# A change to a kernel

A Trainium2 kernel in raw Bass. Each change is traced through the code before it is run; then its result is given, and at the end why.

## The kernel

This version passes the check below.

~~~python
from contextlib import ExitStack
import concourse.bass as bass
from concourse import mybir
F32 = mybir.dt.float32
F32R = mybir.dt.float32r
F16 = mybir.dt.float16
I32 = mybir.dt.int32
ALU = mybir.AluOpType
ACT = mybir.ActivationFunctionType
P = 128
HOT_TABLE = 1000
HOT_ROWS = 8
MAX_HOT = 8
DVE, SCALAR = 0, 1
def dlrm_tower(nc, dense, ids, tables, w1, b1, w2, b2, w3, y):
    B, D = dense.shape
    NF = len(tables)
    FEATS = NF + 1
    PAIRS = FEATS * NF // 2
    H1, H2 = w2.shape
    TILES = B // P
    UNITS = TILES // 2
    UNIT = 2 * P
    assert D == P and w1.shape[0] == 2 * D + PAIRS and TILES == 2 * UNITS and UNITS % 2 == 0
    HOT = []
    for f in reversed(range(NF - 1)):
        if len(HOT) < MAX_HOT and f + 1 not in HOT[:1] and tables[f].shape[0] == tables[f + 1].shape[0] == HOT_TABLE:
            HOT = [f, f + 1] + HOT
    COLD = [f for f in range(NF) if f not in HOT]
    NH, NC = len(HOT), len(COLD)
    HOT_P = HOT_TABLE // HOT_ROWS
    HOT_RUNS = NH // 2
    STAGES = 5
    assert NH % 2 == 0 and HOT_P <= P
    turned_features = [0] + [f + 1 for f in COLD]
    slot_of = {f: n for n, f in enumerate(turned_features)}
    cold = []
    for f in turned_features:
        if cold and len(cold[-1]) < 4 and cold[-1][-1] == f - 1:
            cold[-1].append(f)
        else:
            cold.append([f])
    COLD_RUNS = [cold, cold[:-1] + [cold[-1][:1], cold[-1][1:]] if HOT_RUNS % 2 else cold]
    NCOLD = [len(runs) for runs in COLD_RUNS]
    TURNS = sum(NCOLD)
    FIRST = (NCOLD[0] + 1) // 2
    GATHERS = [[f - 1 for run in cold[:FIRST] for f in run if f], [f - 1 for run in cold[FIRST:] for f in run]]
    assert len(cold[-1]) > 1 and (TURNS + HOT_RUNS) % 2 == 0
    SPAN = [slice(fields[0], fields[-1] + 1) for fields in GATHERS]
    PIECES = 8
    CUT = 5
    spaced = [[] for _ in range(PIECES)]
    for n in range(HOT_RUNS):
        spaced[n * PIECES // HOT_RUNS].append(("hot", n))
    for n in range(NCOLD[0]):
        spaced[n].append(("cold", n))
    eager = [[("hot", n) for n in range(HOT_RUNS)] + [("cold", 0)]] + [[("cold", n)] for n in range(1, NCOLD[0])]
    eager += [[]] * (PIECES - len(eager))
    second = [[("cold", n)] if n < NCOLD[1] else [] for n in range(PIECES)]
    assert NCOLD[1] <= PIECES
    def engine_of(kind, run):
        return DVE if kind == "cold" and run % 3 == 0 else SCALAR
    def number(first_unit):
        out, made = {}, [0, 0]
        for slot, plan in enumerate([eager if first_unit else spaced, second]):
            for piece in plan:
                for kind, run in piece:
                    who = engine_of(kind, run)
                    out[slot, kind, run] = (len(out) % 2, who, made[who])
                    made[who] += 1
        return out, made
    NUMBERED = {first: number(first)[0] for first in (True, False)}
    COPIES = number(False)[1]
    def is_first(u):
        return isinstance(u, int) and u == 0
    def plan_of(u, slot):
        return second if slot else eager if is_first(u) else spaced
    ROWS = 32
    GROUP = P // ROWS
    IN_BANK = 4
    GRAMS = 4
    COLS = FEATS - 1
    WIDE = GROUP * COLS
    Q = -(-COLS // GROUP)
    PQ = -(-PAIRS // P)
    K1 = PQ + 1
    M1, M2 = H1 // P, H2 // P
    HUSES = M1 + M2
    assert GRAMS * 2 * IN_BANK * GROUP == P and ROWS >= FEATS and IN_BANK * WIDE <= 512
    with ExitStack() as ctx:
        def sb(name, shape, dt=F32):
            return ctx.enter_context(nc.sbuf_tensor(name, shape, dt))
        def ps(name, shape, dt=F32):
            return ctx.enter_context(nc.psum_tensor(name, shape, dt))
        def sem(name):
            return ctx.enter_context(nc.semaphore(name))
        idx = sb("idx", [P, TILES + 2, NF], I32)
        idx_slot = sb("idx_slot", [P, 2, NF], I32)
        emb = sb("emb", [P, 2, NC + 1, D])
        ident = sb("ident", [P, P])
        xT = sb("xT", [P, 2, P, ROWS])
        denseT = [sb(f"denseT{i}", [P, UNIT]) for i in range(2)]
        held = sb("held", [P, NH, P])
        hot = sb("hot", [HOT_P, NH, 2, HOT_ROWS, D], F32R)
        onehot = [sb(f"onehot{i}", [HOT_P, HOT_ROWS, UNIT], F32R) for i in range(2)]
        row_of = sb("row_of", [HOT_P, HOT_ROWS])
        hot_idx = sb("hot_idx", [P, TILES, NH])
        hot_idxT = sb("hot_idxT", [P, B], F16)
        pick = sb("pick", [P, NH, P], F16)
        with nc.sbuf_tensor("stage", [HOT_P, STAGES, HOT_ROWS * D], F32) as stage:
            pass
        z = [sb(f"z{i}", [P, Q, UNIT]) for i in range(2)]
        z_pack = sb("z_pack", [P, PQ, UNIT])
        z_high = sb("z_high", [P, K1, UNIT], F32R)
        z_low = sb("z_low", [P, K1, UNIT], F32R)
        with nc.sbuf_tensor("wz", [P, K1, H1], F32) as wz:
            pass
        wz_low = sb("wz_low", [P, K1, H1], F32R)
        wz_high = sb("wz_high", [P, K1, H1], F32R)
        with nc.sbuf_tensor("w2s", [P, M1, H2], F32) as w2s:
            pass
        w2_low = sb("w2_low", [P, M1, H2], F32R)
        w2_high = sb("w2_high", [P, M1, H2], F32R)
        w3s = sb("w3s", [P, M2])
        b1s = sb("b1s", [P, M1])
        b2s = sb("b2s", [P, M2])
        with nc.sbuf_tensor("wd2", [P, H1], F32) as wd2, nc.sbuf_tensor("ones", [P, P], F32) as ones:
            pass
        h1_high = sb("h1_high", [P, M1, UNIT], F32R)
        h1_low = sb("h1_low", [P, M1, UNIT], F32R)
        h1 = sb("h1", [P, 2, UNIT])
        h2 = sb("h2", [P, M2, UNIT])
        y_sb = sb("y_sb", [P, TILES])
        t_ps = [ps(f"t_ps{i}", [P, 4, P]) for i in range(2)]
        g_ps = [ps(f"g_ps{i}", [P, 2, 512]) for i in range(2)]
        h_ps = ps("h_ps", [P, 512])
        s_ps = ps("s_ps", [P, 2, UNIT])
        idx_landed = sem("idx_landed")
        dense_landed = [sem(f"dense_landed{s}") for s in range(2)]
        gathered = [[sem(f"gathered{s}_{part}") for part in range(2)] for s in range(2)]
        table_landed = [sem(f"table_landed{s}") for s in range(STAGES)]
        wd_landed = sem("wd_landed")
        bias_landed = sem("bias_landed")
        ones_set = sem("ones_set")
        ident_ready = sem("ident_ready")
        rows_numbered = sem("rows_numbered")
        idx_pad_zero = sem("idx_pad_zero")
        pads_zero = sem("pads_zero")
        hot_idxT_zero = sem("hot_idxT_zero")
        wz_zero = sem("wz_zero")
        wd_summed = sem("wd_summed")
        weights_high = sem("weights_high")
        weights_cut = sem("weights_cut")
        hot_idx_ready = sem("hot_idx_ready")
        hot_idx_turned = sem("hot_idx_turned")
        hot_idxT_ready = sem("hot_idxT_ready")
        pick_ready = sem("pick_ready")
        table_high = sem("table_high")
        table_cut = sem("table_cut")
        idx_copied = sem("idx_copied")
        parts_begun = sem("parts_begun")
        loads_begun = sem("loads_begun")
        turned = sem("turned")
        spread = sem("spread")
        onehot_ready = sem("onehot_ready")
        looked_up = sem("looked_up")
        copied = [sem("copied_dve"), sem("copied_act")]
        held_moved = sem("held_moved")
        dense_high = sem("dense_high")
        dense_cut = sem("dense_cut")
        gram_done = sem("gram_done")
        z_dve = sem("z_dve")
        z_act = sem("z_act")
        z_packed = sem("z_packed")
        z_high_cut = sem("z_high_cut")
        z_cut = sem("z_cut")
        h_done = sem("h_done")
        h_ready = sem("h_ready")
        h_low_cut = sem("h_low_cut")
        y_done = sem("y_done")
        y_copied = sem("y_copied")
        y_stored = sem("y_stored")
        block = ctx.enter_context(nc.Block())
        dense_tiles = dense.rearrange("(p t) d -> p t d", t=TILES)
        PACK, row = [], 0
        for f in range(COLS):
            r0 = row
            while r0 < row + COLS - f:
                r1 = min(row + COLS - f, (r0 // P + 1) * P)
                PACK.append((r0 // P, r0 % P, r0 % P + r1 - r0, f, f + 1 + r0 - row))
                r0 = r1
            row += COLS - f
        @block.sync
        def _(sp):
            sp.dma_start(idx[:, 0:TILES, :], ids.rearrange("(p t) f -> p t f", t=TILES)).then_inc(idx_landed, 16)
            def load_dense(t, slot):
                sp.dma_start(emb[:, slot, 0, :], dense_tiles[:, bass.ds(t, 1), :].rearrange("p o d -> p (o d)")
                             ).then_inc(dense_landed[slot], 16)
            def load_next_dense(u, slot):
                sp.wait_ge(turned, TURNS * u + NCOLD[0] * slot + 1)
                sp.sem_inc(loads_begun, 1)
                load_dense(2 * u + 2 + slot, slot)
            def pack(u, parity):
                sp.wait_ge(z_dve, 2 * GRAMS * (u + 1))
                sp.sem_inc(loads_begun, 1)
                sp.wait_ge(z_act, 2 * GRAMS * (u + 1))
                sp.sem_inc(loads_begun, 1)
                if not is_first(u):
                    sp.wait_ge(z_cut, u)
                    sp.sem_inc(loads_begun, 1)
                for chunk, r0, r1, f, g in PACK:
                    part = ROWS * (f % GROUP) + g
                    sp.dma_start(z_pack[r0:r1, chunk, :], z[parity][part:part + r1 - r0, f // GROUP, :]
                                 ).then_inc(z_packed, 16)
            for h, f in enumerate(HOT):
                if h >= STAGES:
                    sp.wait_ge(table_cut, h - STAGES + 1)
                sp.dma_start(stage[:, h % STAGES, :], tables[f].rearrange("(p k) d -> p (k d)", k=HOT_ROWS)
                             ).then_inc(table_landed[h % STAGES], 16)
                if h == 1:
                    for slot in range(2):
                        load_dense(slot, slot)
            load_next_dense(0, 0)
            load_next_dense(0, 1)
            load_next_dense(1, 0)
            sp.wait_ge(pads_zero, 1)
            pack(0, 0)
            load_next_dense(1, 1)
            with sp.Fori(1, UNITS // 2 - 1) as v:
                for parity in range(2):
                    load_next_dense(2 * v + parity, 0)
                    pack(2 * v + parity - 1, 1 - parity)
                    load_next_dense(2 * v + parity, 1)
            load_next_dense(UNITS - 2, 0)
            pack(UNITS - 3, 1)
            load_next_dense(UNITS - 2, 1)
            pack(UNITS - 2, 0)
            pack(UNITS - 1, 1)
            sp.wait_ge(y_copied, UNITS + 1)
            sp.dma_start(y.rearrange("(p t) o -> p (t o)", t=TILES), y_sb[:]).then_inc(y_stored, 16)
            sp.wait_ge(y_stored, 16)
        @block.gpsimd
        def _(pool):
            pool.memset(ones[:], 1.0).then_inc(ones_set, 1)
            pool.wait_ge(ones_set, 1)
            pool.affine_select(out=ident[:], in_=ones[:], compare_op=ALU.is_equal, fill=0.0, base=0,
                               pattern=[[-1, P]], channel_multiplier=1).then_inc(ident_ready, 1)
            pool.iota(row_of[:], [[1, HOT_ROWS]], base=0, channel_multiplier=HOT_ROWS,
                      allow_small_or_imprecise_dtypes=True).then_inc(rows_numbered, 1)
            with pool.Fori(0, UNITS) as u:
                for slot in range(2):
                    for part in range(2):
                        pool.wait_ge(idx_copied, 4 * u + 2 * slot + part + 1)
                        pool.sem_inc(parts_begun, 1)
                        for f in GATHERS[part]:
                            pool.indirect_dma_start(
                                emb[:, slot, slot_of[f + 1], :], None, tables[f][:, :],
                                bass.IndirectOffsetOnAxis(ap=idx_slot[:, slot, f:f + 1], axis=0)
                            ).then_inc(gathered[slot][part], 16)
        @block.tensor
        def _(pe):
            def spread_indices(u, c):
                if not (is_first(u) and c == 0):
                    pe.wait_ge(onehot_ready, NH * u + 2 * c)
                for n in range(2):
                    last = pe.matmul(s_ps[:, n, :], pick[:, 2 * c + n, :], hot_idxT[:, bass.ds(UNIT * u, UNIT)],
                                     start=True, stop=True)
                last.then_inc(spread, 1)
            def look_up(u, c, bank):
                for n in range(2):
                    h = 2 * c + n
                    if is_first(u):
                        pe.wait_ge(table_cut, h + 1)
                    pe.wait_ge(onehot_ready, NH * u + h + 1)
                    if n == 1 and c + 1 < HOT_RUNS:
                        spread_indices(u, c + 1)
                    out = t_ps[bank][:, 2 * n:2 * n + 2, :].rearrange("d a s -> d (a s)")
                    for part in (1, 0):
                        for k in range(HOT_ROWS):
                            last = pe.matmul(out, hot[:, h, part, k, :], onehot[n][:, k, :],
                                             start=(part == 1 and k == 0), stop=(part == 0 and k == HOT_ROWS - 1))
                    last.then_inc(looked_up, 1)
            def turn(u, slot, run, bank):
                if run == 0:
                    pe.wait_ge(dense_landed[slot], 16 * (u + 1))
                if run in (0, FIRST):
                    part = run // FIRST
                    pe.wait_ge(gathered[slot][part], 16 * len(GATHERS[part]) * (u + 1))
                for n, f in enumerate(COLD_RUNS[slot][run]):
                    last = pe.transpose(t_ps[bank][:, n, :], emb[:, slot, slot_of[f], :], ident[:])
                last.then_inc(turned, 1)
            def fill(u, slot, kind, run):
                bank, _, _ = NUMBERED[is_first(u)][slot, kind, run]
                before = [k for k in NUMBERED[is_first(u)] if NUMBERED[is_first(u)][k][0] == bank]
                at = before.index((slot, kind, run))
                if at:
                    _, who, n = NUMBERED[is_first(u)][before[at - 1]]
                    pe.wait_ge(copied[who], COPIES[who] * u + n + 1)
                elif not is_first(u):
                    was = is_first(u - 1) if isinstance(u, int) else False
                    last = [k for k in NUMBERED[was] if NUMBERED[was][k][0] == bank][-1]
                    _, who, n = NUMBERED[was][last]
                    pe.wait_ge(copied[who], COPIES[who] * (u - 1) + n + 1)
                if kind == "hot":
                    look_up(u, run, bank)
                else:
                    turn(u, slot, run, bank)
            def gram(u, slot, i):
                m = 2 * GRAMS * u + GRAMS * slot + i // 2
                if i == 0:
                    for who in (DVE, SCALAR):
                        n = 1 + max(v[2] for k, v in NUMBERED[False].items() if k[0] <= slot and v[1] == who)
                        pe.wait_ge(copied[who], COPIES[who] * u + n)
                    if slot:
                        pe.wait_ge(held_moved, u + 1)
                if i % 2 == 0 and not (is_first(u) and slot == 0 and i < 4):
                    pe.wait_ge(z_dve, m - 1)
                    pe.wait_ge(z_act, m - 1)
                x = xT[:, slot]
                for n in range(IN_BANK):
                    s0 = GROUP * (IN_BANK * i + n)
                    last = pe.matmul(g_ps[i // 2 % 2][0:P - ROWS + FEATS, i % 2, n * WIDE:(n + 1) * WIDE],
                                     x[:, s0:s0 + GROUP, :].rearrange("d s f -> d (s f)")[:, 0:P - ROWS + FEATS],
                                     x[:, s0:s0 + GROUP, 0:COLS], start=True, stop=True)
                if i % 2 == 1:
                    last.then_inc(gram_done, 1)
            def in_parts(out, w_high, w_low, x_high, x_low, start, stop):
                pe.matmul(out, w_low, x_high, start=start, stop=False)
                pe.matmul(out, w_high, x_low, start=False, stop=False)
                return pe.matmul(out, w_high, x_high, start=False, stop=stop)
            def layers(u, i):
                out = h_ps[:, 0:UNIT]
                if i < M1:
                    if i == 0:
                        pe.wait_ge(y_copied, u + 1)
                        pe.wait_ge(z_cut, u + 1)
                        pe.wait_ge(dense_cut, u + 1)
                    else:
                        pe.wait_ge(h_ready, HUSES * u + i)
                    cols = slice(P * i, P * (i + 1))
                    for q in range(K1):
                        last = in_parts(out, wz_high[:, q, cols], wz_low[:, q, cols], z_high[:, q, :],
                                        z_low[:, q, :], q == 0, q == K1 - 1)
                    last.then_inc(h_done, 1)
                elif i < HUSES:
                    cols = slice(P * (i - M1), P * (i - M1 + 1))
                    pe.wait_ge(h_ready, HUSES * u + i)
                    if i == M1:
                        pe.wait_ge(h_low_cut, M1 * (u + 1) + 2)
                    for k in range(M1):
                        last = in_parts(out, w2_high[:, k, cols], w2_low[:, k, cols], h1_high[:, k, :],
                                        h1_low[:, k, :], k == 0, k == M1 - 1)
                    last.then_inc(h_done, 1)
                elif i == HUSES:
                    pe.wait_ge(h_ready, HUSES * (u + 1))
                    for tile in range(2):
                        for c in range(M2):
                            last = pe.matmul(h_ps[:, tile:tile + 1], h2[:, c, P * tile:P * (tile + 1)],
                                             w3s[:, c:c + 1], start=(c == 0), stop=(c == M2 - 1))
                    last.then_inc(y_done, 1)
            def step(u, slot, new=True, grams=True, done=True, ahead=True):
                for i in range(PIECES):
                    if new:
                        for kind, run in plan_of(u, slot)[i]:
                            fill(u, slot, kind, run)
                    if grams:
                        gram(u if slot else u - 1, 1 - slot, i)
                    if new and ahead and slot and i == 0:
                        spread_indices(u + 1, 0)
                    if slot and done:
                        layers(u - 2, i)
            pe.wait_ge(ident_ready, 1)
            pe.wait_ge(hot_idx_ready, 1)
            for t in range(TILES):
                c = t // 4
                last = pe.transpose(g_ps[c // 2][0:NH, c % 2, P * (t % 4):P * (t % 4 + 1)], hot_idx[:, t, :],
                                    ident[:])
            last.then_inc(hot_idx_turned, 1)
            pe.wait_ge(hot_idxT_ready, 1)
            pe.wait_ge(pick_ready, 1)
            spread_indices(0, 0)
            step(0, 0, grams=False)
            pe.wait_ge(pads_zero, 1)
            step(0, 1, done=False)
            step(1, 0)
            step(1, 1, done=False)
            pe.wait_ge(weights_cut, 2)
            pe.wait_ge(bias_landed, 64)
            with pe.Fori(2, UNITS - 1) as u:
                step(u, 0)
                step(u, 1)
            step(UNITS - 1, 0)
            step(UNITS - 1, 1, ahead=False)
            step(UNITS, 0, new=False)
            step(UNITS, 1, new=False, grams=False)
            step(UNITS + 1, 1, new=False, grams=False)
        def copy_bank(engine, copy, u, parity, slot, kind, run):
            bank, who, _ = NUMBERED[is_first(u)][slot, kind, run]
            if kind == "cold":
                engine.wait_ge(turned, TURNS * u + NCOLD[0] * slot + run + 1)
                runs = COLD_RUNS[slot][run]
                if run == 0:
                    if slot == 0 and not (isinstance(u, int) and u < 2):
                        engine.wait_ge(dense_cut, u - 1)
                    copy(denseT[parity][:, P * slot:P * (slot + 1)], t_ps[bank][:, 0, :])
                copy(xT[:, slot, :, runs[0]:runs[-1] + 1].rearrange("d s f -> d f s"),
                     t_ps[bank][:, 0:len(runs), :]).then_inc(copied[who], 1)
            else:
                engine.wait_ge(looked_up, NH * u + 2 * run + 2)
                f0, f1 = HOT[2 * run] + 1, HOT[2 * run + 1] + 1
                both = t_ps[bank][:].rearrange("d (h a) s -> d h a s", h=2)
                copy(xT[:, 0, :, f0:f1 + 1:f1 - f0].rearrange("d s f -> d f s"), both[:, :, 0, :])
                copy(held[:, 2 * run:2 * run + 2, :], both[:, :, 1, :]).then_inc(copied[who], 1)
        def copy_pairs(engine, copy, u, parity, slot, m, members, done):
            if slot == 0 and m == 0 and not (isinstance(u, int) and u < 2):
                engine.wait_ge(z_packed, 16 * len(PACK) * (u - 1))
            engine.wait_ge(gram_done, 2 * GRAMS * u + GRAMS * slot + m + 1)
            g = g_ps[m % 2][:, :, 0:IN_BANK * WIDE].rearrange("r e (n s c) -> r e n s c", n=IN_BANK, s=GROUP)
            size = 2 * GROUP * IN_BANK
            s0 = P * slot + size * m
            zz = z[parity][:, :, s0:s0 + size].rearrange("r q (e n s) -> r s e n q", e=2, s=GROUP)
            for s in members:
                for j in range(GROUP):
                    nq = -(-(COLS - j) // GROUP)
                    last = copy(zz[ROWS * j:ROWS * j + FEATS, s, :, :, 0:nq],
                                g[ROWS * s:ROWS * s + FEATS, :, :, s, j:j + GROUP * (nq - 1) + 1:GROUP])
            last.then_inc(done, 1)
        @block.vector
        def _(dve):
            dve.memset(idx[:, TILES:, :], 0).then_inc(idx_pad_zero, 1)
            dve.wait_ge(idx_landed, 16)
            for slot in range(2):
                for part in range(2):
                    dve.tensor_copy(idx_slot[:, slot, SPAN[part]], idx[:, slot, SPAN[part]]).then_inc(idx_copied, 1)
            for h, f in enumerate(HOT):
                last = dve.tensor_copy(hot_idx[:, :, h], idx[:, 0:TILES, f])
            last.then_inc(hot_idx_ready, 1)
            dve.memset(hot_idxT[:], 0.0).then_inc(hot_idxT_zero, 1)
            dve.wait_ge(ident_ready, 1)
            for h in range(NH):
                last = dve.tensor_copy(pick[:, h, :], ident[:, h:h + 1].to_broadcast([P, P]))
            last.then_inc(pick_ready, 1)
            dve.memset(wz[:, PQ - 1, :], 0.0).then_inc(wz_zero, 1)
            dve.sem_inc(h_low_cut, 2)
            def one_hot(u, h):
                dve.wait_ge(spread, HOT_RUNS * u + h // 2 + 1)
                if not (is_first(u) and h < 2):
                    dve.wait_ge(looked_up, NH * u + h - 1)
                here = s_ps[0:HOT_P, h % 2, :].unsqueeze(1).to_broadcast([HOT_P, HOT_ROWS, UNIT])
                rows = row_of[:].unsqueeze(2).to_broadcast([HOT_P, HOT_ROWS, UNIT])
                dve.tensor_tensor(onehot[h % 2][:], here, rows, ALU.is_equal).then_inc(onehot_ready, 1)
            def cut_table(h):
                dve.wait_ge(table_high, h + 1)
                part = hot[:, h].rearrange("p a k d -> p a (k d)")
                dve.tensor_tensor(part[:, 1, :], stage[:, h % STAGES, :], part[:, 0, :].bitcast(F32),
                                  ALU.subtract).then_inc(table_cut, 1)
            def cut_dense(u, parity):
                dve.wait_ge(dense_high, u + 1)
                dve.tensor_tensor(z_low[:, PQ, :], denseT[parity][:], z_high[:, PQ, :].bitcast(F32),
                                  ALU.subtract).then_inc(dense_cut, 1)
            def cut_z(u):
                dve.wait_ge(z_high_cut, u + 1)
                dve.tensor_tensor(z_low[:, 0:PQ, :], z_pack[:], z_high[:, 0:PQ, :].bitcast(F32),
                                  ALU.subtract).then_inc(z_cut, 1)
            def step(u, parity, slot, new=True, grams=True, done=True, ahead=True):
                if slot == 0 and done:
                    cut_dense(u - 2, parity)
                for i in range(PIECES):
                    if new:
                        for kind, run in plan_of(u, slot)[i]:
                            if kind == "hot" and run + 1 < HOT_RUNS:
                                one_hot(u, 2 * run + 2)
                                if is_first(u):
                                    one_hot(u, 2 * run + 3)
                        if i and slot == 0 and not is_first(u):
                            for kind, run in plan_of(u, slot)[i - 1]:
                                if kind == "hot" and run + 1 < HOT_RUNS:
                                    one_hot(u, 2 * run + 3)
                        for kind, run in plan_of(u, slot)[i]:
                            if engine_of(kind, run) == DVE:
                                copy_bank(dve, dve.tensor_copy, u, parity, slot, kind, run)
                    if grams and i % 2 == 1:
                        copy_pairs(dve, dve.tensor_copy, u if slot else u - 1, parity if slot else 1 - parity, 1 - slot,
                                   i // 2, (0, 1), z_dve)
                    if new and i in (FIRST - 1, NCOLD[slot] - 1):
                        part = int(i >= FIRST)
                        dve.wait_ge(turned, TURNS * u + NCOLD[0] * slot + i + 1)
                        dve.tensor_copy(idx_slot[:, slot, SPAN[part]], idx[:, bass.ds(2 * u + slot + 2, 1), SPAN[part]]
                                        .rearrange("p o f -> p (o f)")).then_inc(idx_copied, 1)
                    if slot == 0 and done and i == CUT:
                        cut_z(u - 2)
                    if slot and done and i < M1:
                        dve.wait_ge(h_ready, HUSES * (u - 2) + i + 1)
                        dve.tensor_tensor(h1_low[:, i, :], h1[:, i % 2, :], h1_high[:, i, :].bitcast(F32),
                                          ALU.subtract).then_inc(h_low_cut, 1)
                    if new and ahead and slot and i in (2, 4):
                        one_hot(u + 1, i // 2 - 1)
            dve.wait_ge(rows_numbered, 1)
            cut_table(0)
            one_hot(0, 0)
            cut_table(1)
            one_hot(0, 1)
            for h in range(2, NH):
                cut_table(h)
            dve.wait_ge(idx_pad_zero, 1)
            dve.memset(xT[:, :, :, FEATS:ROWS], 0.0)
            dve.wait_ge(table_cut, NH)
            dve.memset(z_pack[:, PQ - 1, :], 0.0).then_inc(pads_zero, 1)
            step(0, 0, 0, grams=False, done=False)
            dve.wait_ge(pads_zero, 1)
            step(0, 0, 1, done=False)
            dve.wait_ge(wd_landed, 64)
            dve.tensor_tensor(wz[:, PQ, :], wz[:, PQ, :], wd2[:], ALU.add).then_inc(wd_summed, 1)
            step(1, 1, 0, done=False)
            dve.wait_ge(weights_high, 2)
            dve.tensor_tensor(wz_low[:], wz[:], wz_high[:].bitcast(F32), ALU.subtract).then_inc(weights_cut, 1)
            dve.tensor_tensor(w2_low[:], w2s[:], w2_high[:].bitcast(F32), ALU.subtract).then_inc(weights_cut, 1)
            step(1, 1, 1, done=False)
            with dve.Fori(1, UNITS // 2 - 1) as v:
                for parity in range(2):
                    step(2 * v + parity, parity, 0)
                    step(2 * v + parity, parity, 1)
            step(UNITS - 2, 0, 0)
            step(UNITS - 2, 0, 1)
            step(UNITS - 1, 1, 0)
            step(UNITS - 1, 1, 1, ahead=False)
            step(UNITS, 0, 0, new=False)
            step(UNITS, 0, 1, new=False, grams=False)
            step(UNITS + 1, 1, 0, new=False, grams=False)
            step(UNITS + 1, 1, 1, new=False, grams=False)
        @block.scalar
        def _(act):
            act.dma_start(w2s[:], w2.rearrange("(m p) n -> p m n", p=P)).then_inc(bias_landed, 16)
            with nc.allow_non_contiguous_dma(reason="a few hundred words, once"):
                act.dma_start(b1s[:], b1.rearrange("(m p) -> p m", p=P)).then_inc(bias_landed, 16)
                act.dma_start(b2s[:], b2.rearrange("(m p) -> p m", p=P)).then_inc(bias_landed, 16)
                act.dma_start(w3s[:], w3.rearrange("(m p) o -> p (m o)", p=P)).then_inc(bias_landed, 16)
            act.sem_inc(y_copied, 1)
            def table_part(h):
                act.wait_ge(table_landed[h % STAGES], 16 * (h // STAGES + 1))
                act.copy(hot[:, h, 0].rearrange("p k d -> p (k d)"), stage[:, h % STAGES, :]).then_inc(table_high, 1)
            act.wait_ge(hot_idxT_zero, 1)
            act.wait_ge(hot_idx_turned, 1)
            for c in range(4):
                last = act.copy(hot_idxT[0:NH, 512 * c:512 * (c + 1)], g_ps[c // 2][0:NH, c % 2, :])
            last.then_inc(hot_idxT_ready, 1)
            for h in range(NH):
                table_part(h)
            act.dma_start(wd2[:], w1[D + PAIRS:2 * D + PAIRS, :]).then_inc(wd_landed, 16)
            act.dma_start(wz[:, PQ, :], w1[0:D, :]).then_inc(wd_landed, 16)
            act.dma_start(wz[:, 0:PQ - 1, :], w1[D:D + (PQ - 1) * P, :].rearrange("(q p) n -> p q n", p=P)).then_inc(wd_landed, 16)
            act.wait_ge(wz_zero, 1)
            act.dma_start(wz[0:PAIRS - (PQ - 1) * P, PQ - 1, :], w1[D + (PQ - 1) * P:D + PAIRS, :]).then_inc(wd_landed, 16)
            def cut_dense(u, parity):
                act.wait_ge(copied[DVE], COPIES[DVE] * u + NUMBERED[False][1, "cold", 0][2] + 1)
                act.copy(z_high[:, PQ, :], denseT[parity][:]).then_inc(dense_high, 1)
            def cut_z(u):
                act.wait_ge(z_packed, 16 * len(PACK) * (u + 1))
                act.copy(z_high[:, 0:PQ, :], z_pack[:]).then_inc(z_high_cut, 1)
            def move_held(u):
                act.wait_ge(copied[SCALAR], COPIES[SCALAR] * u + 1 + max(
                    v[2] for k, v in NUMBERED[is_first(u)].items() if k[1] == "hot"))
                h = 0
                while h < NH:
                    n = 1
                    while h + n < NH and HOT[h + n] == HOT[h] + n:
                        n += 1
                    f0 = HOT[h] + 1
                    last = act.copy(xT[:, 1, :, f0:f0 + n].rearrange("d s f -> d f s"), held[:, h:h + n, :])
                    h += n
                last.then_inc(held_moved, 1)
            def layers(u, i):
                if i < HUSES:
                    act.wait_ge(h_done, HUSES * u + i + 1)
                    if i < M1:
                        act.wait_ge(h_low_cut, M1 * u + i + 1)
                        act.activation(h1_high[:, i, :], h_ps[:, 0:UNIT], ACT.Relu, bias=b1s[:, i:i + 1])
                        act.activation(h1[:, i % 2, :], h_ps[:, 0:UNIT], ACT.Relu,
                                       bias=b1s[:, i:i + 1]).then_inc(h_ready, 1)
                    else:
                        act.activation(h2[:, i - M1, :], h_ps[:, 0:UNIT], ACT.Relu,
                                       bias=b2s[:, i - M1:i - M1 + 1]).then_inc(h_ready, 1)
                elif i == HUSES:
                    act.wait_ge(y_done, u + 1)
                    act.copy(y_sb[:, bass.ds(2 * u, 2)], h_ps[:, 0:2]).then_inc(y_copied, 1)
            def step(u, parity, slot, new=True, grams=True, done=True):
                if slot == 0 and done:
                    cut_dense(u - 2, parity)
                if slot and new:
                    move_held(u)
                for i in range(PIECES):
                    if new:
                        for kind, run in plan_of(u, slot)[i]:
                            if engine_of(kind, run) == SCALAR:
                                copy_bank(act, act.copy, u, parity, slot, kind, run)
                    if grams and i % 2 == 1:
                        copy_pairs(act, act.copy, u if slot else u - 1, parity if slot else 1 - parity, 1 - slot,
                                   i // 2, (2, 3), z_act)
                    if slot == 0 and done and i == CUT:
                        cut_z(u - 2)
                    if slot and done:
                        layers(u - 2, i)
            step(0, 0, 0, grams=False, done=False)
            act.wait_ge(pads_zero, 1)
            step(0, 0, 1, done=False)
            step(1, 1, 0, done=False)
            act.wait_ge(wd_summed, 1)
            act.copy(wz_high[:], wz[:]).then_inc(weights_high, 1)
            act.wait_ge(bias_landed, 64)
            act.copy(w2_high[:], w2s[:]).then_inc(weights_high, 1)
            step(1, 1, 1, done=False)
            with act.Fori(1, UNITS // 2 - 1) as v:
                for parity in range(2):
                    step(2 * v + parity, parity, 0)
                    step(2 * v + parity, parity, 1)
            step(UNITS - 2, 0, 0)
            step(UNITS - 2, 0, 1)
            step(UNITS - 1, 1, 0)
            step(UNITS - 1, 1, 1)
            step(UNITS, 0, 0, new=False)
            step(UNITS, 0, 1, new=False, grams=False)
            step(UNITS + 1, 1, 0, new=False, grams=False)
            step(UNITS + 1, 1, 1, new=False, grams=False)
def kernel(**inputs):
    import numpy as _np
    import concourse.bacc as _bacc
    from concourse import mybir as _mybir
    from concourse.bass_utils import run_bass_kernel_spmd as _run
    nc = _bacc.Bacc("TRN2", target_bir_lowering=False, num_devices=1)
    arrays, aps = {}, {}
    for name, value in inputs.items():
        a = _np.ascontiguousarray(value)
        arrays[f"in_{name}"] = a
        aps[name] = nc.dram_tensor(f"in_{name}", a.shape, _mybir.dt.from_np(a.dtype), kind="ExternalInput").ap()
    n_tables = aps["ids"].shape[1]
    y = nc.dram_tensor("out_y", (aps["ids"].shape[0], 1), _mybir.dt.float32, kind="ExternalOutput").ap()
    dlrm_tower(nc, aps["r_dense_features"], aps["ids"], [aps[f"tbl_{f}"] for f in range(n_tables)],
               aps["W_top1"], aps["b_top1"], aps["W_top2"], aps["b_top2"], aps["W_top3"], y)
    r = _run(nc, [arrays], core_ids=[0])
    return r.results[0]["out_y"]
~~~

## The check

Each version is built for the chip and then run in the instruction-level simulator with its race detector on. The run must end, and the outputs must be finite and agree with the reference within bounds. A version can fail by a data race, a semaphore race, a deadlock, NaN or inf, wrong values, a read of memory that it has not written, or a refusal by the build. The simulator fills memory that was never written with NaN and refuses most reads of bytes that still belong to an earlier tile.

## Change 1, to the kernel above

~~~diff
--- before.py
+++ after.py
@@ -54,12 +54,14 @@
         spaced[n * PIECES // HOT_RUNS].append(("hot", n))
     for n in range(NCOLD[0]):
         spaced[n].append(("cold", n))
-    eager = [[("hot", n) for n in range(HOT_RUNS)] + [("cold", 0)]] + [[("cold", n)] for n in range(1, NCOLD[0])]
-    eager += [[]] * (PIECES - len(eager))
+    eager = [[("cold", n)] if n < NCOLD[0] else [] for n in range(PIECES)]
+    eager[0] = [("hot", n) for n in range(HOT_RUNS // 2)] + eager[0]
+    for n in range(HOT_RUNS // 2, HOT_RUNS):
+        eager[FIRST + n - HOT_RUNS // 2].append(("hot", n))
     second = [[("cold", n)] if n < NCOLD[1] else [] for n in range(PIECES)]
     assert NCOLD[1] <= PIECES
     def engine_of(kind, run):
-        return DVE if kind == "cold" and run % 3 == 0 else SCALAR
+        return DVE if kind == "cold" and run == 0 else SCALAR
     def number(first_unit):
         out, made = {}, [0, 0]
         for slot, plan in enumerate([eager if first_unit else spaced, second]):
@@ -159,7 +161,7 @@
         table_cut = sem("table_cut")
         idx_copied = sem("idx_copied")
         parts_begun = sem("parts_begun")
-        loads_begun = sem("loads_begun")
+        sp_waited = sem("sp_waited")
         turned = sem("turned")
         spread = sem("spread")
         onehot_ready = sem("onehot_ready")
@@ -172,6 +174,7 @@
         z_dve = sem("z_dve")
         z_act = sem("z_act")
         z_packed = sem("z_packed")
+        last_z_packed = sem("last_z_packed")
         z_high_cut = sem("z_high_cut")
         z_cut = sem("z_cut")
         h_done = sem("h_done")
@@ -190,6 +193,9 @@
                 PACK.append((r0 // P, r0 % P, r0 % P + r1 - r0, f, f + 1 + r0 - row))
                 r0 = r1
             row += COLS - f
+        last_pack = emb[:, 0, 0:2 * PQ, :].rearrange("p (q t) d -> p q (t d)", q=PQ)
+        def layer_bank(i, two_banks):
+            return s_ps[:, 0, :] if two_banks and i % 2 else h_ps[:, 0:UNIT]
         @block.sync
         def _(sp):
             sp.dma_start(idx[:, 0:TILES, :], ids.rearrange("(p t) f -> p t f", t=TILES)).then_inc(idx_landed, 16)
@@ -198,20 +204,20 @@
                              ).then_inc(dense_landed[slot], 16)
             def load_next_dense(u, slot):
                 sp.wait_ge(turned, TURNS * u + NCOLD[0] * slot + 1)
-                sp.sem_inc(loads_begun, 1)
+                sp.sem_inc(sp_waited, 1)
                 load_dense(2 * u + 2 + slot, slot)
-            def pack(u, parity):
+            def pack(u, parity, out, done):
                 sp.wait_ge(z_dve, 2 * GRAMS * (u + 1))
-                sp.sem_inc(loads_begun, 1)
+                sp.sem_inc(sp_waited, 1)
                 sp.wait_ge(z_act, 2 * GRAMS * (u + 1))
-                sp.sem_inc(loads_begun, 1)
-                if not is_first(u):
+                sp.sem_inc(sp_waited, 1)
+                if out is z_pack and not is_first(u):
                     sp.wait_ge(z_cut, u)
-                    sp.sem_inc(loads_begun, 1)
+                    sp.sem_inc(sp_waited, 1)
                 for chunk, r0, r1, f, g in PACK:
                     part = ROWS * (f % GROUP) + g
-                    sp.dma_start(z_pack[r0:r1, chunk, :], z[parity][part:part + r1 - r0, f // GROUP, :]
-                                 ).then_inc(z_packed, 16)
+                    sp.dma_start(out[r0:r1, chunk, :], z[parity][part:part + r1 - r0, f // GROUP, :]
+                                 ).then_inc(done, 16)
             for h, f in enumerate(HOT):
                 if h >= STAGES:
                     sp.wait_ge(table_cut, h - STAGES + 1)
@@ -224,18 +230,18 @@
             load_next_dense(0, 1)
             load_next_dense(1, 0)
             sp.wait_ge(pads_zero, 1)
-            pack(0, 0)
+            pack(0, 0, z_pack, z_packed)
             load_next_dense(1, 1)
             with sp.Fori(1, UNITS // 2 - 1) as v:
                 for parity in range(2):
                     load_next_dense(2 * v + parity, 0)
-                    pack(2 * v + parity - 1, 1 - parity)
+                    pack(2 * v + parity - 1, 1 - parity, z_pack, z_packed)
                     load_next_dense(2 * v + parity, 1)
             load_next_dense(UNITS - 2, 0)
-            pack(UNITS - 3, 1)
+            pack(UNITS - 3, 1, z_pack, z_packed)
             load_next_dense(UNITS - 2, 1)
-            pack(UNITS - 2, 0)
-            pack(UNITS - 1, 1)
+            pack(UNITS - 2, 0, z_pack, z_packed)
+            pack(UNITS - 1, 1, last_pack, last_z_packed)
             sp.wait_ge(y_copied, UNITS + 1)
             sp.dma_start(y.rearrange("(p t) o -> p (t o)", t=TILES), y_sb[:]).then_inc(y_stored, 16)
             sp.wait_ge(y_stored, 16)
@@ -328,31 +334,32 @@
                 pe.matmul(out, w_low, x_high, start=start, stop=False)
                 pe.matmul(out, w_high, x_low, start=False, stop=False)
                 return pe.matmul(out, w_high, x_high, start=False, stop=stop)
-            def layers(u, i):
-                out = h_ps[:, 0:UNIT]
+            def layers(u, i, two_banks=False):
+                out = layer_bank(i, two_banks)
+                if i == 0:
+                    pe.wait_ge(y_copied, u + 1)
+                    pe.wait_ge(z_cut, u + 1)
+                    pe.wait_ge(dense_cut, u + 1)
+                elif not two_banks or i in (M1, HUSES):
+                    pe.wait_ge(h_ready, HUSES * u + i)
+                elif i > 1:
+                    pe.wait_ge(h_ready, HUSES * u + i - 1)
                 if i < M1:
-                    if i == 0:
-                        pe.wait_ge(y_copied, u + 1)
-                        pe.wait_ge(z_cut, u + 1)
-                        pe.wait_ge(dense_cut, u + 1)
-                    else:
-                        pe.wait_ge(h_ready, HUSES * u + i)
                     cols = slice(P * i, P * (i + 1))
                     for q in range(K1):
-                        last = in_parts(out, wz_high[:, q, cols], wz_low[:, q, cols], z_high[:, q, :],
-                                        z_low[:, q, :], q == 0, q == K1 - 1)
+                        rows = PAIRS - P * q if q == PQ - 1 else P
+                        last = in_parts(out, wz_high[0:rows, q, cols], wz_low[0:rows, q, cols],
+                                        z_high[0:rows, q, :], z_low[0:rows, q, :], q == 0, q == K1 - 1)
                     last.then_inc(h_done, 1)
                 elif i < HUSES:
                     cols = slice(P * (i - M1), P * (i - M1 + 1))
-                    pe.wait_ge(h_ready, HUSES * u + i)
                     if i == M1:
                         pe.wait_ge(h_low_cut, M1 * (u + 1) + 2)
                     for k in range(M1):
                         last = in_parts(out, w2_high[:, k, cols], w2_low[:, k, cols], h1_high[:, k, :],
                                         h1_low[:, k, :], k == 0, k == M1 - 1)
                     last.then_inc(h_done, 1)
-                elif i == HUSES:
-                    pe.wait_ge(h_ready, HUSES * (u + 1))
+                else:
                     for tile in range(2):
                         for c in range(M2):
                             last = pe.matmul(h_ps[:, tile:tile + 1], h2[:, c, P * tile:P * (tile + 1)],
@@ -367,7 +374,7 @@
                         gram(u if slot else u - 1, 1 - slot, i)
                     if new and ahead and slot and i == 0:
                         spread_indices(u + 1, 0)
-                    if slot and done:
+                    if slot and done and i <= HUSES:
                         layers(u - 2, i)
             pe.wait_ge(ident_ready, 1)
             pe.wait_ge(hot_idx_ready, 1)
@@ -390,10 +397,11 @@
                 step(u, 0)
                 step(u, 1)
             step(UNITS - 1, 0)
-            step(UNITS - 1, 1, ahead=False)
+            step(UNITS - 1, 1, done=False, ahead=False)
             step(UNITS, 0, new=False)
-            step(UNITS, 1, new=False, grams=False)
-            step(UNITS + 1, 1, new=False, grams=False)
+            for u in range(UNITS - 3, UNITS):
+                for i in range(HUSES + 1):
+                    layers(u, i, two_banks=True)
         def copy_bank(engine, copy, u, parity, slot, kind, run):
             bank, who, _ = NUMBERED[is_first(u)][slot, kind, run]
             if kind == "cold":
@@ -442,6 +450,7 @@
             last.then_inc(pick_ready, 1)
             dve.memset(wz[:, PQ - 1, :], 0.0).then_inc(wz_zero, 1)
             dve.sem_inc(h_low_cut, 2)
+            dve.memset(xT[:, :, :, FEATS:ROWS], 0.0)
             def one_hot(u, h):
                 dve.wait_ge(spread, HOT_RUNS * u + h // 2 + 1)
                 if not (is_first(u) and h < 2):
@@ -458,10 +467,14 @@
                 dve.wait_ge(dense_high, u + 1)
                 dve.tensor_tensor(z_low[:, PQ, :], denseT[parity][:], z_high[:, PQ, :].bitcast(F32),
                                   ALU.subtract).then_inc(dense_cut, 1)
-            def cut_z(u):
+            def cut_z(u, packed):
                 dve.wait_ge(z_high_cut, u + 1)
-                dve.tensor_tensor(z_low[:, 0:PQ, :], z_pack[:], z_high[:, 0:PQ, :].bitcast(F32),
+                dve.tensor_tensor(z_low[:, 0:PQ, :], packed, z_high[:, 0:PQ, :].bitcast(F32),
                                   ALU.subtract).then_inc(z_cut, 1)
+            def cut_h(u, i):
+                dve.wait_ge(h_ready, HUSES * u + i + 1)
+                dve.tensor_tensor(h1_low[:, i, :], h1[:, i % 2, :], h1_high[:, i, :].bitcast(F32),
+                                  ALU.subtract).then_inc(h_low_cut, 1)
             def step(u, parity, slot, new=True, grams=True, done=True, ahead=True):
                 if slot == 0 and done:
                     cut_dense(u - 2, parity)
@@ -472,6 +485,8 @@
                                 one_hot(u, 2 * run + 2)
                                 if is_first(u):
                                     one_hot(u, 2 * run + 3)
+                                    for h in range(2 * run + 4, min(2 * run + 6, NH)):
+                                        cut_table(h)
                         if i and slot == 0 and not is_first(u):
                             for kind, run in plan_of(u, slot)[i - 1]:
                                 if kind == "hot" and run + 1 < HOT_RUNS:
@@ -481,18 +496,16 @@
                                 copy_bank(dve, dve.tensor_copy, u, parity, slot, kind, run)
                     if grams and i % 2 == 1:
                         copy_pairs(dve, dve.tensor_copy, u if slot else u - 1, parity if slot else 1 - parity, 1 - slot,
-                                   i // 2, (0, 1), z_dve)
+                                   i // 2, (0,), z_dve)
                     if new and i in (FIRST - 1, NCOLD[slot] - 1):
                         part = int(i >= FIRST)
                         dve.wait_ge(turned, TURNS * u + NCOLD[0] * slot + i + 1)
                         dve.tensor_copy(idx_slot[:, slot, SPAN[part]], idx[:, bass.ds(2 * u + slot + 2, 1), SPAN[part]]
                                         .rearrange("p o f -> p (o f)")).then_inc(idx_copied, 1)
                     if slot == 0 and done and i == CUT:
-                        cut_z(u - 2)
+                        cut_z(u - 2, z_pack[:])
                     if slot and done and i < M1:
-                        dve.wait_ge(h_ready, HUSES * (u - 2) + i + 1)
-                        dve.tensor_tensor(h1_low[:, i, :], h1[:, i % 2, :], h1_high[:, i, :].bitcast(F32),
-                                          ALU.subtract).then_inc(h_low_cut, 1)
+                        cut_h(u - 2, i)
                     if new and ahead and slot and i in (2, 4):
                         one_hot(u + 1, i // 2 - 1)
             dve.wait_ge(rows_numbered, 1)
@@ -500,13 +513,12 @@
             one_hot(0, 0)
             cut_table(1)
             one_hot(0, 1)
-            for h in range(2, NH):
-                cut_table(h)
+            cut_table(2)
+            cut_table(3)
             dve.wait_ge(idx_pad_zero, 1)
-            dve.memset(xT[:, :, :, FEATS:ROWS], 0.0)
+            step(0, 0, 0, grams=False, done=False)
             dve.wait_ge(table_cut, NH)
             dve.memset(z_pack[:, PQ - 1, :], 0.0).then_inc(pads_zero, 1)
-            step(0, 0, 0, grams=False, done=False)
             dve.wait_ge(pads_zero, 1)
             step(0, 0, 1, done=False)
             dve.wait_ge(wd_landed, 64)
@@ -523,11 +535,18 @@
             step(UNITS - 2, 0, 0)
             step(UNITS - 2, 0, 1)
             step(UNITS - 1, 1, 0)
-            step(UNITS - 1, 1, 1, ahead=False)
-            step(UNITS, 0, 0, new=False)
-            step(UNITS, 0, 1, new=False, grams=False)
-            step(UNITS + 1, 1, 0, new=False, grams=False)
-            step(UNITS + 1, 1, 1, new=False, grams=False)
+            step(UNITS - 1, 1, 1, done=False, ahead=False)
+            step(UNITS, 0, 0, new=False, done=False)
+            for i in range(M1):
+                cut_h(UNITS - 3, i)
+            cut_dense(UNITS - 2, 0)
+            cut_z(UNITS - 2, z_pack[:])
+            for i in range(M1):
+                cut_h(UNITS - 2, i)
+            cut_dense(UNITS - 1, 1)
+            cut_z(UNITS - 1, last_pack)
+            for i in range(M1):
+                cut_h(UNITS - 1, i)
         @block.scalar
         def _(act):
             act.dma_start(w2s[:], w2.rearrange("(m p) n -> p m n", p=P)).then_inc(bias_landed, 16)
@@ -539,6 +558,8 @@
             def table_part(h):
                 act.wait_ge(table_landed[h % STAGES], 16 * (h // STAGES + 1))
                 act.copy(hot[:, h, 0].rearrange("p k d -> p (k d)"), stage[:, h % STAGES, :]).then_inc(table_high, 1)
+            act.wait_ge(ident_ready, 1)
+            act.copy(y_sb[:], ident[:, 0:TILES])
             act.wait_ge(hot_idxT_zero, 1)
             act.wait_ge(hot_idx_turned, 1)
             for c in range(4):
@@ -554,9 +575,12 @@
             def cut_dense(u, parity):
                 act.wait_ge(copied[DVE], COPIES[DVE] * u + NUMBERED[False][1, "cold", 0][2] + 1)
                 act.copy(z_high[:, PQ, :], denseT[parity][:]).then_inc(dense_high, 1)
-            def cut_z(u):
-                act.wait_ge(z_packed, 16 * len(PACK) * (u + 1))
-                act.copy(z_high[:, 0:PQ, :], z_pack[:]).then_inc(z_high_cut, 1)
+            def cut_z(u, packed):
+                if packed is last_pack:
+                    act.wait_ge(last_z_packed, 16 * len(PACK))
+                else:
+                    act.wait_ge(z_packed, 16 * len(PACK) * (u + 1))
+                act.copy(z_high[:, 0:PQ, :], packed).then_inc(z_high_cut, 1)
             def move_held(u):
                 act.wait_ge(copied[SCALAR], COPIES[SCALAR] * u + 1 + max(
                     v[2] for k, v in NUMBERED[is_first(u)].items() if k[1] == "hot"))
@@ -569,18 +593,19 @@
                     last = act.copy(xT[:, 1, :, f0:f0 + n].rearrange("d s f -> d f s"), held[:, h:h + n, :])
                     h += n
                 last.then_inc(held_moved, 1)
-            def layers(u, i):
+            def layers(u, i, two_banks=False):
+                out = layer_bank(i, two_banks)
                 if i < HUSES:
                     act.wait_ge(h_done, HUSES * u + i + 1)
                     if i < M1:
                         act.wait_ge(h_low_cut, M1 * u + i + 1)
-                        act.activation(h1_high[:, i, :], h_ps[:, 0:UNIT], ACT.Relu, bias=b1s[:, i:i + 1])
-                        act.activation(h1[:, i % 2, :], h_ps[:, 0:UNIT], ACT.Relu,
+                        act.activation(h1_high[:, i, :], out, ACT.Relu, bias=b1s[:, i:i + 1])
+                        act.activation(h1[:, i % 2, :], out, ACT.Relu,
                                        bias=b1s[:, i:i + 1]).then_inc(h_ready, 1)
                     else:
-                        act.activation(h2[:, i - M1, :], h_ps[:, 0:UNIT], ACT.Relu,
+                        act.activation(h2[:, i - M1, :], out, ACT.Relu,
                                        bias=b2s[:, i - M1:i - M1 + 1]).then_inc(h_ready, 1)
-                elif i == HUSES:
+                else:
                     act.wait_ge(y_done, u + 1)
                     act.copy(y_sb[:, bass.ds(2 * u, 2)], h_ps[:, 0:2]).then_inc(y_copied, 1)
             def step(u, parity, slot, new=True, grams=True, done=True):
@@ -595,10 +620,10 @@
                                 copy_bank(act, act.copy, u, parity, slot, kind, run)
                     if grams and i % 2 == 1:
                         copy_pairs(act, act.copy, u if slot else u - 1, parity if slot else 1 - parity, 1 - slot,
-                                   i // 2, (2, 3), z_act)
+                                   i // 2, (1, 2, 3), z_act)
                     if slot == 0 and done and i == CUT:
-                        cut_z(u - 2)
-                    if slot and done:
+                        cut_z(u - 2, z_pack[:])
+                    if slot and done and i <= HUSES:
                         layers(u - 2, i)
             step(0, 0, 0, grams=False, done=False)
             act.wait_ge(pads_zero, 1)
@@ -616,11 +641,22 @@
             step(UNITS - 2, 0, 0)
             step(UNITS - 2, 0, 1)
             step(UNITS - 1, 1, 0)
-            step(UNITS - 1, 1, 1)
-            step(UNITS, 0, 0, new=False)
-            step(UNITS, 0, 1, new=False, grams=False)
-            step(UNITS + 1, 1, 0, new=False, grams=False)
-            step(UNITS + 1, 1, 1, new=False, grams=False)
+            step(UNITS - 1, 1, 1, done=False)
+            step(UNITS, 0, 0, new=False, done=False)
+            for i in range(M1):
+                layers(UNITS - 3, i, two_banks=True)
+            cut_dense(UNITS - 2, 0)
+            cut_z(UNITS - 2, z_pack[:])
+            for i in range(M1, HUSES + 1):
+                layers(UNITS - 3, i, two_banks=True)
+            for i in range(M1):
+                layers(UNITS - 2, i, two_banks=True)
+            cut_dense(UNITS - 1, 1)
+            for i in range(M1, HUSES + 1):
+                layers(UNITS - 2, i, two_banks=True)
+            cut_z(UNITS - 1, last_pack)
+            for i in range(HUSES + 1):
+                layers(UNITS - 1, i, two_banks=True)
 def kernel(**inputs):
     import numpy as _np
     import concourse.bacc as _bacc
~~~

### Trace

1. Hunks in order.
- `eager` puts the first half of the hot runs in piece 0 and the rest from piece FIRST. `engine_of` gives DVE only cold run 0.
- `loads_begun` is renamed `sp_waited`; `last_z_packed` is new.
- `last_pack` is a view of `emb` slot 0; `layer_bank` picks `h_ps` or `s_ps[:, 0, :]`.
- `pack` takes a target and a semaphore; the last one goes to `last_pack`.
- PE `layers` gets `two_banks`, new waits and short `rows`; the tail is rewritten.
- DVE: the xT memset is earlier, `cut_table(4..)` moves inside step(0), the z_pack memset follows step(0,0,0), `copy_pairs` keeps member 0, and the tail is rewritten.
- ACT: y_sb is filled from ident, members become 1 to 3, and the tail is rewritten.

2. Sizes. The four 512-column copies into `hot_idxT` give B=2048, TILES=16, UNITS=8. NF, H1 and H2 are not printed. Working values NF=26, FEATS=27, PAIRS=351, PQ=3, K1=4, H1=512, H2=256 give M1=4, M2=2, HUSES=6. NH is at most 8; 8 is taken.

3. Does the first unit deadlock? DVE: cut 0, one_hot 0, cut 1, one_hot 1, cuts 2 and 3, then step piece 0. For hot run 0, one_hot(2) needs spread 2 and looked_up 1. PE in hot 0 does h=0 (table_cut 1, onehot_ready 1), then for h=1 takes `spread_indices(u, c + 1)` after onehot_ready 2, so spread is 2. one_hot(3) needs looked_up 2, which follows. Then cuts 4 and 5. Hot run 1: one_hot(4) needs spread 3 and looked_up 3. PE's h=2 and h=3 need table_cut 3 and 4, and onehot_ready 3 and 4, all available. one_hot(5) needs looked_up 4. Then cuts 6 and 7, eight in all. No cycle here.

4. Can the cuts starve the table loads? SP loads h=5, 6, 7 after table_cut 1, 2, 3, and cuts 0 to 3 precede the step. ACT runs every `table_part` before its first bank copy, needing at most table 7 and so cut 2. PE's cold 0 waits for ACT's hot 0 copy, which that permits.

5. Hot 2 and 3 sit in pieces FIRST and FIRST+1. Before them DVE waits `turned` = FIRST for the index copy; PE has turned those runs earlier. At piece FIRST, one_hot(6) needs spread 4 and looked_up 5. PE's h=4 needs onehot_ready 5 and table_cut 5, its h=5 issues spread c=3 after onehot_ready 6. one_hot(7) needs looked_up 6. This advances.

6. Counts in `NUMBERED`. Each plan holds the same set, so COPIES is equal for both; DVE makes 2 per unit (slot 0 n=0, slot 1 n=1). PE, DVE and ACT all walk `plan_of` in the order `number` uses. `cut_dense` waits for copied[DVE] at 2u+2, both denseT halves. `move_held` takes the maximum hot number from the plan in use, and ACT reaches it in slot 1.

7. `stage` was released before z, z_pack and z_high were allocated, so these share its bytes. Can anything now write them before the last cut? In step(0,0,0) grams is off, so z is untouched. Afterwards `dve.wait_ge(table_cut, NH)` precedes the z_pack memset, and PE, ACT, DVE and SP wait `pads_zero` before grams, pair copies and pack. Each cut waits table_high, so ACT's stage reads are past too. The pad memset of xT is earlier on DVE's FIFO than the `pads_zero` increment; ACT's concurrent xT writes go to columns below FEATS.

8. `copy_pairs`: DVE reads quadrant 0 of g_ps, ACT quadrants 1 to 3. The Trainium skill's PSUM page says engines in different quadrants of one bank do not collide. z elements are split by `s`, so the writes are disjoint; counts per m stay one each.

9. `last_pack`: emb slot 0, the first six positions of the feature axis, regrouped as [128, 3, 256]. Does an unfinished reader or gather remain? The pool loop ends at u=7, and the last dense loads are tiles 14 and 15. `pack(UNITS - 1, ...)` waits z_dve and z_act at 64, which come after gram_done, which PE reaches after every turn, themselves after `gathered` and `dense_landed`. So emb is quiet. It skips z_cut, but writes different bytes from z_pack, and its own semaphore keeps `z_packed` counts exact.

10. Chunk 2 of last_pack gets only 95 rows; rows 95 to 127 hold finite embedding data. ACT and DVE split them, yet PE uses `rows = PAIRS - P * q` = 95 for q=2, on both operands. For q=3 rows is 128. The pad values therefore never enter a sum, and no never-written byte is read since gathers fill all partitions.

11. `two_banks` waits, u=5. i=0 writes h_ps after y_copied 6; i=1 writes s_ps with no new wait. Who last used s_ps? The final one_hot reads, which PE waited for in look_up; in later units, i=5's reader, covered by h_ready 6u+6 before the y matmuls. i=2 waits h_ready 31 (i=0 read), i=3 waits 32 (i=1 read), i=4 waits 34 and the cuts, i=5 waits 34 (i=3 read), i=6 waits 36. ACT uses the same `layer_bank`. Bank reuse is ordered.

12. Tail buffers. ACT runs layers(5, 0..3), then cut_dense(6) and cut_z(6). The fourth h_done means PE has finished reading z_high and z_low of unit 5. DVE's overwrite of z_low waits dense_high and z_high_cut, inheriting that. Unit 7 does the same after layers(6, 0..3), except that cut_z(7) comes only after layers(6, 4..6).

13. Tail liveness. DVE order is cut_h(5), cut_dense(6), cut_z(6), cut_h(6), cut_dense(7), cut_z(7), cut_h(7). PE's i=4 of unit 5 needs h_low_cut 26; the four cut_h(5) give it. ACT's cut_z(6) needs pack 6, which needs z_cut 6 from cut_z(5) in step(7,1,0), still done there. ACT's i=2 needs h_low_cut M1*u+3, met by cut_h i=0 plus the initial 2. Pack 7 needs z counts from step(8), before the tail on both engines. SP ends at y_copied 9: initial 1 plus eight.

14. The y_sb copy follows `ident_ready`; later column copies wait for y_done, behind PE's wait for `hot_idxT_ready`, which ACT increments after the y_sb copy, and y_sb is read only after y_copied. All operands are SBUF or PSUM on legal engines, and `emb` needs NC+1 of at least 6, true with 18 cold tables.

15. Weighing: no fault survives. The riskiest access is the last pack into emb slot 0, closed by `sp.wait_ge(z_dve, 2 * GRAMS * (u + 1))` and its z_act twin, with the 95-row matmul closing the stale rows. The remaining doubt is the unprinted sizes. The forecast is a pass.

Verdict before the run: it passes the check (chance of passing: 85 in 100).

### Result

The version passed the check.

## Why change 1 passed

A near version deadlocked:

~~~text
DeadlockException: Deadlock detected!
simulate(): machine quiescent with 7 timeline(s) still parked — deadlock:
  Core 0: PE waits for ACT, ACT waits for PE.
  The program has branches, so an instruction said to be still to come may never run.
  Core 0: PE is stuck at I-1561 (RegisterAlu, just before kernel.py:285): h_ready (Sem149) is 6 and must be >= 7. ACT I-3352 (Activation, kernel.py:599) adds 1 on each pass of its loop, and ACT is stuck in that loop at I-3477; 35 more instructions would add to it.
[cut]
~~~

From that version to this one (the hunks that bear on the fault; 7 others are left out):

~~~diff
--- before.py
+++ after.py
@@ -359,5 +360,5 @@
                                         h1_low[:, k, :], k == 0, k == M1 - 1)
                     last.then_inc(h_done, 1)
-                elif i == HUSES:
+                else:
                     for tile in range(2):
                         for c in range(M2):
@@ -374,5 +375,5 @@
                     if new and ahead and slot and i == 0:
                         spread_indices(u + 1, 0)
-                    if slot and done:
+                    if slot and done and i <= HUSES:
                         layers(u - 2, i)
             pe.wait_ge(ident_ready, 1)
~~~

The easiest place to break is the hoisted wait in PE `layers`. Before the change each wait sat inside a branch, and `elif i == HUSES` let any larger `i` fall through with no effect. Now `elif not two_banks or i in (M1, HUSES)` runs `pe.wait_ge(h_ready, HUSES * u + i)` before the layer branches, for every `i` above 0 that `step` passes in. `step` loops over `range(PIECES)`, which is 0 to 7. What keeps it right is `if slot and done and i <= HUSES:` in PE's `step`.

The near version had `if slot and done:` there. Its PE stopped with `h_ready` at 6 and a wait for 7. That fits unit 0 in the loop at `i` = 7: with step 2's HUSES of 6, 6·0 + 7 = 7. One unit gives exactly six `h_ready` increments. The seventh comes from ACT's first layer of unit 1, which waits for an `h_done` that PE would issue only on its next trip. So PE waits for ACT and ACT for PE, as the message says. The pairing with `i` = 7 is recomputed from the code; the message prints only the values.

The `elif i == HUSES:` to `else:` hunk needs the same guard: without it `i` = 7 would also enter the y matmuls (not run). The rule, that a wait needs an increment reachable before it, comes from the code and the message.

On a chip. No chip run of this version is shown, and a pass in the simulator leaves that open.

The trace in hindsight. The forecast was right. The place that broke the near version was not examined: no step runs PE's in-loop `layers` at `i` = 7 against `i <= HUSES`. Step 13 traces liveness only in the tail, where `range(HUSES + 1)` bounds `i`. The nearest work is steps 11 and 13, whose recounted values hold: 31, 32, 34, 34 and 36 for `h_ready`, 26 for `h_low_cut`, 9 for `y_copied`.

Step 2 worked from unprinted sizes; the near version's `h_ready` of 6 supports HUSES = 6, while NF and PAIRS stay assumed, so the 95 rows in step 10 rest on that guess. The pass settles, in the simulator, the shared bytes of step 7, the reuse of `emb` in step 9 and the disjoint z writes of step 8. The quadrant rule in step 8 rests on the skill page, since the listed checks name no PSUM collision.

To carry over. When a wait is hoisted out of guarded branches to the top of a helper, run every index the callers pass, including those that used to match no branch, and check that each threshold is reachable before the wait.
